# A change to a kernel

A Trainium2 kernel in raw Bass for eight cores. Each change is traced through the code before it is run; then its result is given, and at the end why.

## The inputs

From the reference program:

~~~python
kernel_name = 'mk_cond_resid_d1_seqx_r2_9ccacd'
_drawn_inputs = setup_inputs
def setup_inputs(seed: int=0):
    np.random.seed(seed)
    _w = jnp.asarray
    def _rec_inputs():
        import jax
        import jax.numpy as jnp
        _rk = jax.random.key(seed)
        x = -0.000125 + 0.9999 * jax.random.normal(jax.random.fold_in(_rk, 1), (4, 1024, 512), jnp.float32)
        _lenS = 1024 - jax.random.randint(jax.random.fold_in(_rk, 7), (4,), 0, max(1, 1024 // 4) + 1, jnp.int32)
        _lenS2 = 1024 - jax.random.randint(jax.random.fold_in(_rk, 8), (4,), 0, max(1, 1024 // 4) + 1, jnp.int32)
        cond_1024 = 0.00782532 + 1.00527 * jax.random.normal(jax.random.fold_in(_rk, 11), (4, 512), jnp.float32)
        return (x, cond_1024)
    x, cond_1024 = _rec_inputs()
    def _L0_cond_setup():
        import jax, jax.numpy as jnp
        import numpy as np
        NHID = 512
        NHEAD = 16
        HEAD_DIM = 64
        B, L = (8, 2048)
        key = jax.random.key(seed)
        ks = jax.random.split(key, 12)
        s_in = 1.0 / np.sqrt(NHID)
        s_o = 1.0 / np.sqrt(NHEAD * HEAD_DIM)
        return {'x': jax.random.normal(ks[0], (B, L, NHID), dtype=jnp.float32), 'ax': jax.random.normal(ks[1], (B, NHID), dtype=jnp.float32), 'WQ_w': jax.random.normal(ks[2], (NHID, NHEAD * HEAD_DIM), dtype=jnp.float32) * s_in, 'WQ_b': jnp.zeros((NHEAD * HEAD_DIM,), dtype=jnp.float32), 'WK_w': jax.random.normal(ks[3], (NHID, NHEAD * HEAD_DIM), dtype=jnp.float32) * s_in, 'WK_b': jnp.zeros((NHEAD * HEAD_DIM,), dtype=jnp.float32), 'WV_w': jax.random.normal(ks[4], (NHID, NHEAD * HEAD_DIM), dtype=jnp.float32) * s_in, 'WV_b': jnp.zeros((NHEAD * HEAD_DIM,), dtype=jnp.float32), 'WO_w': jax.random.normal(ks[5], (NHEAD * HEAD_DIM, NHID), dtype=jnp.float32) * s_o, 'WO_b': jnp.zeros((NHID,), dtype=jnp.float32)}
    _L0_cond_all = _L0_cond_setup()
    _L0_cond_in = {k: v for k, v in _L0_cond_all.items() if k in ('WQ_w', 'WQ_b', 'WK_w', 'WK_b', 'WV_w', 'WV_b', 'WO_w', 'WO_b')}
    del _L0_cond_all
    return {'x': x, 'cond_1024': cond_1024, 'L0_cond_WQ_w': _L0_cond_in['WQ_w'], 'L0_cond_WQ_b': _L0_cond_in['WQ_b'], 'L0_cond_WK_w': _L0_cond_in['WK_w'], 'L0_cond_WK_b': _L0_cond_in['WK_b'], 'L0_cond_WV_w': _L0_cond_in['WV_w'], 'L0_cond_WV_b': _L0_cond_in['WV_b'], 'L0_cond_WO_w': _L0_cond_in['WO_w'], 'L0_cond_WO_b': _L0_cond_in['WO_b']}
def setup_inputs(seed=0):
    import zlib
    import numpy as np
    out = dict(_drawn_inputs(seed))
    spreads = {'L0_cond_WQ_b': (0.0, 0.1),
     'L0_cond_WK_b': (0.0, 0.1),
     'L0_cond_WV_b': (0.0, 0.301),
     'L0_cond_WO_b': (0.0, 0.1)}
    factors = {}
    for name, (base, spread) in spreads.items():
        noise = np.random.default_rng([zlib.crc32(name.encode()), seed]).standard_normal(out[name].shape)
        drawn = base * np.exp(spread * noise) if base else spread * noise
        out[name] = jnp.asarray(drawn.astype(out[name].dtype))
    for name, factor in factors.items():
        out[name] = (out[name] * factor).astype(out[name].dtype)
    return out
~~~

## The kernel

This version passes the check below.

~~~python
from contextlib import ExitStack
from itertools import islice
import concourse.bass as bass
from concourse import mybir
F32 = mybir.dt.float32
F32R = mybir.dt.float32r
ALU = mybir.AluOpType
AX = mybir.AxisListType
ACT = mybir.ActivationFunctionType
P = 128
CORES = 8
BATCHES = 4
TOK = 512
HALF = TOK // 2
C = 512
KC = C // P
HEADS = 16
HD = 64
CH = HEADS * HD
NC = CH // P
LANES = P // HEADS
STRIP = 32
GROUPS = P // STRIP
GT = HALF // GROUPS
BANK = 512
TAPS = 3
XCOLS = HALF + 2
SCALE = HD ** -0.5
RING = 8
S_SLOTS = 4
V_SLOTS = 3
PAIRS = 3
VALS = 4
TILES = TOK // P
X_PIECES = (KC, 1)
X_DONE = (0, X_PIECES[0])
WARM = 8
WARM_BETWEEN = 3
ITEMS = [(w, c) for c in range(NC) for w in "kq"] + [("v", c) for c in range(NC)]
ITEMS += [("o", c) for c in range(NC)] + [("x", t) for t in range(TILES)]
ORDER = {item: n for n, item in enumerate(ITEMS)}
SPLIT = [i for i in ITEMS if i[0] in "kqo"]
DVE_LOW = [("q", 0)]
POOL_LOW = [i for i in SPLIT if i not in DVE_LOW]
DVE_SUMS = [(1, NC - 1)]
def build(nc, xT, wts, cond_rows, bo_rows, biases_in, collect_in, spread_in, out):
    with ExitStack() as ctx:
        def sb(name, shape, dt=F32):
            return ctx.enter_context(nc.sbuf_tensor(name, shape, dt))
        def ps(name, shape):
            return ctx.enter_context(nc.psum_tensor(name, shape, F32))
        def sem(name):
            return ctx.enter_context(nc.semaphore(name))
        w_hi = {w: sb(f"w{w}_hi", [P, NC, C], F32R) for w in "kqo"}
        w_lo = {w: sb(f"w{w}_lo", [P, NC, C], F32R) for w in "kqo"}
        raw = sb("raw", [P, RING, C])
        x_raw = sb("x_raw", [P, 2, KC, XCOLS])
        x_hi, x_lo = sb("x_hi", [P, 2, KC, XCOLS], F32R), sb("x_lo", [P, 2, KC, XCOLS], F32R)
        keys = sb("keys", [P, NC, TOK + 2])
        first_score_term = sb("first_score_term", [P, TAPS + 1, HALF])
        score_terms_apart = sb("score_terms_apart", [P, S_SLOTS - 2, TAPS, HALF])
        score_term = [first_score_term[:], score_terms_apart[:, 0], score_terms_apart[:, 1],
                      x_raw[:, 0].rearrange("p k n -> p (k n)")[:, 0:TAPS * HALF].rearrange("p (j n) -> p j n", j=TAPS)]
        value_term = sb("value_term", [P, V_SLOTS, TAPS, HALF])
        peak = sb("peak", [P, GT])
        expd = sb("expd", [P, TAPS + 1, GT])
        norm = sb("norm", [P, GT])
        group_alpha = sb("group_alpha", [P, TAPS, GT])
        pair_value = sb("pair_value", [P, PAIRS, HALF])
        value = sb("value", [P, VALS, HALF])
        att0_hi, att0_lo = sb("att0_hi", [P, NC, HALF], F32R), sb("att0_lo", [P, NC, HALF], F32R)
        att_hi = [att0_hi[:], w_hi["k"].rearrange("p c n -> p (c n)")[:, 0:NC * HALF].rearrange("p (c n) -> p c n", c=NC)]
        att_lo = [att0_lo[:], w_lo["k"].rearrange("p c n -> p (c n)")[:, 0:NC * HALF].rearrange("p (c n) -> p c n", c=NC)]
        cond = sb("cond", [P, C])
        biases = sb("biases", [P, 3, NC])
        bq, bk, bv = (biases[:, n, :] for n in range(3))
        collect = sb("collect", [P, STRIP])
        spread = sb("spread", [P, GROUPS, P])
        neg_bk = sb("neg_bk", [P, NC])
        neg_cond_key = sb("neg_cond_key", [P, NC])
        cond_key = sb("cond_key", [P, NC])
        cond_value = sb("cond_value", [P, NC])
        cond_value_biased = sb("cond_value_biased", [P, NC])
        key_to_value = sb("key_to_value", [P, NC])
        warm = att0_lo[:, 0, 0:P]
        warm_exp = value[:, 0, 0:1]
        ps_k = [ps(f"ps_k{n}", [P, C]) for n in range(2)]
        ps_q = [ps(f"ps_q{n}", [P, C]) for n in range(2)]
        ps_s = ps("ps_s", [P, 2 * C])
        ps_o0 = [ps(f"ps_o{n}", [P, C]) for n in range(2)]
        ps_o = ps_o0 + ps_k
        logits = [ps_o0[h][:, 0:(TAPS + 1) * GT].rearrange("p (j n) -> p j n", j=TAPS + 1) for h in range(2)]
        inverse = [ps_o0[h][:, (TAPS + 1) * GT:(TAPS + 2) * GT] for h in range(2)]
        cond_row = ps_o0[1][:]
        alpha = ps_s[:, 0:TAPS * HALF].rearrange("p (j n) -> p j n", j=TAPS)
        raw_in = [sem(f"raw_in{s}") for s in range(RING)]
        x_in = [[sem(f"x_in{h}{n}") for n in range(2)] for h in range(2)]
        small_in = sem("small_in")
        cond_in = sem("cond_in")
        collect_in_sb = sem("collect_in_sb")
        spread_in_sb = sem("spread_in_sb")
        stored = sem("stored")
        warm_set = sem("warm_set")
        w_hi_ready = sem("w_hi_ready")
        w_low_dve = sem("w_low_dve")
        w_low_pool = sem("w_low_pool")
        x_hi_ready = sem("x_hi_ready")
        x_low_ready = sem("x_low_ready")
        neg_bk_ready = sem("neg_bk_ready")
        neg_cond_ready = sem("neg_cond_ready")
        k_done = sem("k_done")
        q_done = sem("q_done")
        k_ready = sem("k_ready")
        cond_row_ready = sem("cond_row_ready")
        score_term_ready = sem("score_term_ready")
        scores_collected = sem("scores_collected")
        value_term_ready = sem("value_term_ready")
        pair_ready = sem("pair_ready")
        pool_value_ready = sem("pool_value_ready")
        alpha_ready = sem("alpha_ready")
        dve_step = sem("dve_step")
        shifted_ready = sem("shifted_ready")
        exp_ready = sem("exp_ready")
        group_alpha_ready = sem("group_alpha_ready")
        own_value_ready = sem("own_value_ready")
        cond_value_ready = sem("cond_value_ready")
        wv_used = sem("wv_used")
        att_hi_ready = sem("att_hi_ready")
        att_ready = sem("att_ready")
        resid_ready = sem("resid_ready")
        o_done = sem("o_done")
        out_ready = sem("out_ready")
        block = ctx.enter_context(nc.Block())
        HALVES = [(h, c) for h in range(2) for c in range(NC)]
        SEQ = {hc: n for n, hc in enumerate(HALVES)}
        POOL_SUMS = [hc for hc in HALVES if hc not in DVE_SUMS]
        def value_summed(h, c):
            if (h, c) in DVE_SUMS:
                return own_value_ready, DVE_SUMS.index((h, c)) + 1
            return pool_value_ready, POOL_SUMS.index((h, c)) + 1
        def low_done(item):
            if item in POOL_LOW:
                return w_low_pool, POOL_LOW.index(item) + 1
            return w_low_dve, DVE_LOW.index(item) + 1
        def raw_slot(item):
            n = ORDER[item]
            return raw[:, n % RING, :]
        def raw_arrived(item):
            n = ORDER[item]
            return raw_in[n % RING], 16 * (n // RING + 1)
        def window(c, h):
            first = keys[:, c, h * HALF:(h + 1) * HALF]
            return bass.AP(first.tensor, first.offset, [list(first.ap[0]), [1, TAPS], [1, HALF]])
        def x_piece(h, n):
            return slice(n * KC // X_PIECES[h], (n + 1) * KC // X_PIECES[h])
        def each_tap(row, taps=TAPS):
            return row.unsqueeze(1).to_broadcast([P, taps, row.shape[-1]])
        def group(g):
            return slice(g * GT, (g + 1) * GT)
        @block.sync
        def _(sp):
            def load(item):
                n = ORDER[item]
                if n >= RING:
                    before = ITEMS[n - RING]
                    if before[0] == "v":
                        sp.wait_ge(wv_used, before[1] + 1)
                    else:
                        sp.wait_ge(*low_done(before))
                sp.dma_start(raw_slot(item), wts[item[0]][item[1]]).then_inc(raw_in[n % RING], 16)
            def load_x(h, n):
                k = slice(n * KC // 2, (n + 1) * KC // 2)
                sp.dma_start(x_raw[:, h, k, :], xT[h, :, k, :]).then_inc(x_in[h][n], 16)
            load(("k", 0))
            load_x(0, 0)
            load_x(0, 1)
            load(("q", 0))
            sp.dma_start(biases[:], biases_in).then_inc(small_in, 16)
            for item in ITEMS[2:]:
                load(item)
                if item == ("q", NC - 1):
                    load_x(1, 0)
                    load_x(1, 1)
                if item == ("q", 1):
                    sp.dma_start(collect[:], collect_in).then_inc(collect_in_sb, 16)
                if item == ("q", NC - 2):
                    sp.dma_start(cond[:], cond_rows).then_inc(cond_in, 16)
                if item == ("v", 1):
                    sp.dma_start(spread[:], spread_in).then_inc(spread_in_sb, 16)
            for t in range(TILES):
                sp.wait_ge(out_ready, t + 1)
                sp.dma_start(out[t], raw_slot(("x", t))).then_inc(stored, 16)
            sp.wait_ge(stored, 16 * TILES)
        @block.tensor
        def _(pe):
            def three_passes(dst, stat, mov, before=(), chunks=(range(KC),)):
                steps = [(a, b, k) for ks in chunks for a, b in ((0, 0), (0, 1), (1, 0)) for k in ks]
                for a, b, k in steps:
                    for wait in before:
                        if wait[0] == (a, b, k):
                            pe.wait_ge(*wait[1:])
                    mm = pe.matmul(dst, stat[a](k), mov[b](k), start=(a, b, k) == steps[0], stop=(a, b, k) == steps[-1])
                    if len(chunks) > 1 and (a, b, k) == (1, 0, chunks[0][-1]):
                        warm_up(WARM_BETWEEN)
                return mm
            def warm_up(count):
                for _ in range(count):
                    pe.matmul(ps_o[0][:], warm, warm.unsqueeze(1).to_broadcast([P, C // P, P]), start=True, stop=True)
            def weights(w, c):
                return [lambda k, part=part: part[w][:, c, k * P:(k + 1) * P] for part in (w_hi, w_lo)]
            def tokens(h, cols):
                return [lambda k, part=part: part[:, h, k, cols] for part in (x_hi, x_lo)]
            def keys_of(h, c):
                n = SEQ[h, c]
                before = []
                if h == 0:
                    pe.wait_ge(w_hi_ready, SPLIT.index(("k", c)) + 1)
                    before.append(((1, 0, 0), *low_done(("k", c))))
                if n == 0:
                    before += [((0, b, k), ready, k + 1) for b, ready in enumerate((x_hi_ready, x_low_ready))
                               for k in range(KC)]
                if n >= 2:
                    pe.wait_ge(k_ready, n - 1)
                cols = slice(0, XCOLS) if h == 0 else slice(1, HALF + 1)
                dst = ps_k[n % 2][:, 0:XCOLS if h == 0 else HALF]
                chunks = (range(0, KC // 2), range(KC // 2, KC)) if n == 0 else (range(KC),)
                three_passes(dst, weights("k", c), tokens(h, cols), before, chunks).then_inc(k_done, 1)
            def queries_of(h, c):
                n = SEQ[h, c]
                before = []
                if h == 0:
                    pe.wait_ge(w_hi_ready, SPLIT.index(("q", c)) + 1)
                    before.append(((1, 0, 0), *low_done(("q", c))))
                if n >= 2:
                    pe.wait_ge(score_term_ready, n - 1)
                cols = slice(1, HALF + 1) if h == 0 else slice(0, HALF)
                three_passes(ps_q[n % 2][:, 0:HALF], weights("q", c), tokens(h, cols), before).then_inc(q_done, 1)
            def collect_scores(h, c):
                n = SEQ[h, c]
                if n == 0:
                    pe.wait_ge(collect_in_sb, 16)
                if h == 1 and c == 0:
                    pe.wait_ge(wv_used, NC)
                pe.wait_ge(score_term_ready, n + 1)
                src = score_term[n % S_SLOTS]
                taps = TAPS + 1 if c == 0 else TAPS
                for g in range(GROUPS):
                    mm = pe.matmul(logits[h][g * STRIP:(g + 1) * STRIP, 0:taps], collect[:], src[:, 0:taps, group(g)],
                                   start=c == 0, stop=c == NC - 1)
                mm.then_inc(scores_collected, 1)
            def spread_weights(h):
                if h == 0:
                    pe.wait_ge(spread_in_sb, 16)
                else:
                    pe.wait_ge(value_term_ready, NC)
                pe.wait_ge(group_alpha_ready, h + 1)
                for g in range(GROUPS):
                    pe.matmul(alpha[:, 0:2, group(g)], spread[:, g, :], group_alpha[:, 0:2, :], start=True, stop=True)
                for g in range(GROUPS):
                    mm = pe.matmul(alpha[:, 2, group(g)], spread[:, g, :], group_alpha[:, 2, :], start=True, stop=True)
                mm.then_inc(alpha_ready, 1)
            def output_of(h, c, t):
                pe.wait_ge(att_hi_ready, SEQ[h, c] + 1)
                if h == 0 and t == 0:
                    pe.wait_ge(w_hi_ready, SPLIT.index(("o", c)) + 1)
                    pe.wait_ge(*low_done(("o", c)))
                dst = ps_o[2 * h + t][:]
                hi, lo = (part[h][:, c, t * P:(t + 1) * P] for part in (att_hi, att_lo))
                pe.matmul(dst, hi, w_hi["o"][:, c, :], start=c == 0, stop=False)
                pe.matmul(dst, hi, w_lo["o"][:, c, :], start=False, stop=False)
                if t == 0:
                    pe.wait_ge(att_ready, SEQ[h, c] + 1)
                mm = pe.matmul(dst, lo, w_hi["o"][:, c, :], start=False, stop=c == NC - 1)
                if c == NC - 1:
                    mm.then_inc(o_done, 1)
            pe.wait_ge(warm_set, 1)
            warm_up(WARM)
            for c in range(NC):
                keys_of(0, c)
                if c == 4:
                    for cc in range(4):
                        collect_scores(0, cc)
                queries_of(0, c)
            pe.wait_ge(x_low_ready, sum(X_PIECES))
            for c in range(NC):
                keys_of(1, c)
                if c == 0:
                    for cc in range(4, NC):
                        collect_scores(0, cc)
                if c == 4:
                    for cc in range(4):
                        collect_scores(1, cc)
                if c == 7:
                    for cc in range(4, 7):
                        collect_scores(1, cc)
                queries_of(1, c)
                if c == 1:
                    spread_weights(0)
            for c in range(NC):
                output_of(0, c, 0)
                if c == 1:
                    collect_scores(1, NC - 1)
                if c == 5:
                    spread_weights(1)
            for c in range(NC):
                output_of(0, c, 1)
            pe.wait_ge(k_ready, 2 * NC)
            for c in range(NC):
                for t in range(2):
                    output_of(1, c, t)
        @block.scalar
        def _(act):
            def weight_high(item):
                w, c = item
                act.wait_ge(*raw_arrived(item))
                act.activation(w_hi[w][:, c, :], raw_slot(item), ACT.Copy).then_inc(w_hi_ready, 1)
            def x_high(h, n):
                k = x_piece(h, n)
                for part in range(2):
                    if k.start <= part * KC // 2 < k.stop:
                        act.wait_ge(x_in[h][part], 16)
                act.activation(x_hi[:, h, k, :], x_raw[:, h, k, :], ACT.Copy).then_inc(x_hi_ready, 1)
            def keys_out(h, c):
                n = SEQ[h, c]
                act.wait_ge(k_done, n + 1)
                if h == 0:
                    act.activation(neg_cond_key[:, c:c + 1], ps_k[n % 2][:, 0:1], ACT.Copy,
                                   scale=-1.0).then_inc(neg_cond_ready, 1)
                    if c == 0:
                        act.wait_ge(neg_bk_ready, 1)
                    act.activation(keys[:, c, 0:1], ps_k[n % 2][:, 0:1], ACT.Identity, scale=-1.0,
                                   bias=neg_bk[:, c:c + 1])
                    act.wait_ge(neg_cond_ready, c + 1)
                    src, dst = ps_k[n % 2][:, 1:XCOLS], keys[:, c, 1:XCOLS]
                else:
                    src, dst = ps_k[n % 2][:, 0:HALF], keys[:, c, XCOLS:XCOLS + HALF]
                act.activation(dst, src, ACT.Identity, bias=neg_cond_key[:, c:c + 1]).then_inc(k_ready, 1)
            def exp_of(h):
                act.wait_ge(shifted_ready, h + 1)
                act.activation(expd[:], expd[:], ACT.Exp, scale=-SCALE).then_inc(exp_ready, 1)
            def value_high(h, c):
                act.wait_ge(*value_summed(h, c))
                if h == 0 and c == 0:
                    act.wait_ge(cond_value_ready, 1)
                act.activation(att_hi[h][:, c, :], value[:, SEQ[h, c] % VALS, :], ACT.Identity,
                               bias=cond_value_biased[:, c:c + 1]).then_inc(att_hi_ready, 1)
            act.wait_ge(warm_set, 2)
            act.activation(warm_exp, warm_exp, ACT.Exp)
            weight_high(("k", 0))
            for n in range(X_PIECES[0]):
                x_high(0, n)
            ahead = iter(SPLIT[1:])
            for _ in range(3):
                weight_high(next(ahead))
            for c in range(NC):
                keys_out(0, c)
                if c < NC - 2:
                    for _ in range(2):
                        weight_high(next(ahead))
                if c == 4:
                    act.wait_ge(cond_in, 16)
                    act.activation(cond_row, cond[:], ACT.Copy).then_inc(cond_row_ready, 1)
                if c == 5:
                    x_high(1, 0)
            exp_of(0)
            for c in range(NC):
                keys_out(1, c)
                for item in islice(ahead, 2):
                    weight_high(item)
                if c >= 2:
                    value_high(0, c - 2)
            value_high(0, 6)
            exp_of(1)
            value_high(0, 7)
            for c in range(NC):
                value_high(1, c)
        @block.vector
        def _(dve):
            steps = [0]
            def step(ins):
                steps[0] += 1
                ins.then_inc(dve_step, 1)
                return steps[0]
            def weight_low(item):
                w, c = item
                dve.wait_ge(w_hi_ready, SPLIT.index(item) + 1)
                dve.tensor_tensor(w_lo[w][:, c, :], raw_slot(item), w_hi[w][:, c, :].bitcast(F32),
                                  ALU.subtract).then_inc(w_low_dve, 1)
            def x_low(h, n):
                k = x_piece(h, n)
                dve.wait_ge(x_hi_ready, X_DONE[h] + n + 1)
                dve.tensor_tensor(x_lo[:, h, k, :], x_raw[:, h, k, :], x_hi[:, h, k, :].bitcast(F32),
                                  ALU.subtract).then_inc(x_low_ready, 1)
            def score_terms(h, c):
                n = SEQ[h, c]
                if n >= S_SLOTS:
                    dve.wait_ge(scores_collected, n - S_SLOTS + 1)
                dve.wait_ge(q_done, n + 1)
                dve.wait_ge(k_ready, n + 1)
                if n == 0:
                    dve.wait_ge(small_in, 16)
                dve.scalar_tensor_tensor(score_term[n % S_SLOTS][:, 0:TAPS], each_tap(ps_q[n % 2][:, 0:HALF]),
                                         bq[:, c:c + 1], window(c, h), ALU.add, ALU.mult).then_inc(score_term_ready, 1)
            def value_terms(h, c):
                if c == 0:
                    dve.wait_ge(alpha_ready, h + 1)
                n = SEQ[h, c]
                if n >= V_SLOTS:
                    dve.wait_ge(*value_summed(*HALVES[n - V_SLOTS]))
                dve.scalar_tensor_tensor(value_term[:, n % V_SLOTS], window(c, h), key_to_value[:, c:c + 1], alpha,
                                         ALU.add, ALU.mult).then_inc(value_term_ready, 1)
            def own_value(h, c):
                dve.wait_ge(value_term_ready, SEQ[h, c] + 1)
                if SEQ[h, c] >= VALS:
                    dve.wait_ge(att_ready, SEQ[h, c] - VALS + 1)
                dve.tensor_reduce(value[:, SEQ[h, c] % VALS, :], value_term[:, SEQ[h, c] % V_SLOTS].rearrange("p j n -> p n j"), AX.X,
                                  ALU.add).then_inc(own_value_ready, 1)
            def value_low(h, c):
                dve.wait_ge(att_hi_ready, SEQ[h, c] + 1)
                dve.scalar_tensor_tensor(att_lo[h][:, c, :], value[:, SEQ[h, c] % VALS, :],
                                         cond_value_biased[:, c:c + 1], att_hi[h][:, c, :].bitcast(F32),
                                         ALU.add, ALU.subtract).then_inc(att_ready, 1)
            def cond_value_of(c):
                if c == 0:
                    dve.wait_ge(cond_row_ready, 1)
                dve.wait_ge(*raw_arrived(("v", c)))
                dve.scalar_tensor_tensor(raw_slot(("v", c)), raw_slot(("v", c)), 1.0, cond_row, ALU.mult, ALU.mult,
                                         accum_out=cond_value[:, c:c + 1]).then_inc(wv_used, 1)
            def cond_differences():
                dve.wait_ge(wv_used, NC)
                dve.wait_ge(neg_cond_ready, NC)
                dve.tensor_tensor(cond_value_biased[:], cond_value[:], bv, ALU.add).then_inc(cond_value_ready, 1)
                n = step(dve.tensor_tensor(cond_key[:], bk, neg_cond_key[:], ALU.subtract))
                dve.wait_ge(dve_step, n)
                dve.wait_ge(cond_value_ready, 1)
                n = step(dve.tensor_tensor(key_to_value[:], cond_key[:], cond_value_biased[:], ALU.subtract))
                dve.wait_ge(dve_step, n)
            def logits_shifted(h):
                dve.wait_ge(scores_collected, (h + 1) * NC)
                n = step(dve.tensor_reduce(peak[:], logits[h].rearrange("p j n -> p n j"), AX.X, ALU.max))
                dve.wait_ge(dve_step, n)
                dve.scalar_tensor_tensor(expd[:], each_tap(peak[:], TAPS + 1), 0.0, logits[h], ALU.max,
                                         ALU.subtract).then_inc(shifted_ready, 1)
            def softmax_weights(h):
                dve.wait_ge(exp_ready, h + 1)
                n = step(dve.tensor_reduce(norm[:], expd.rearrange("p j n -> p n j"), AX.X, ALU.add))
                dve.wait_ge(dve_step, n)
                n = step(dve.reciprocal(inverse[h], norm[:]))
                dve.wait_ge(dve_step, n)
                dve.tensor_tensor(group_alpha[:], expd[:, 0:TAPS, :], each_tap(inverse[h]),
                                  ALU.mult).then_inc(group_alpha_ready, 1)
            def add_residual(t):
                dve.wait_ge(o_done, t + 1)
                dve.wait_ge(resid_ready, 16)
                dve.tensor_tensor(raw_slot(("x", t)), ps_o[t][:], raw_slot(("x", t)), ALU.add).then_inc(out_ready, 1)
            dve.memset(warm.bitcast(F32), 0.0).then_inc(warm_set, 1)
            dve.memset(warm_exp, 0.0).then_inc(warm_set, 1)
            dve.memset(first_score_term[:, TAPS, :], 0.0).then_inc(warm_set, 1)
            lows = iter(DVE_LOW)
            for n in range(X_PIECES[0]):
                x_low(0, n)
            weight_low(next(lows))
            dve.wait_ge(small_in, 16)
            dve.tensor_scalar(neg_bk[:], bk, -1.0, None, ALU.mult).then_inc(neg_bk_ready, 1)
            for c in range(NC):
                score_terms(0, c)
                if c == 5:
                    x_low(1, 0)
                for cc in {5: (0, 1), 6: (2, 3, 4), 7: (5, 6, 7)}.get(c, ()):
                    cond_value_of(cc)
            cond_differences()
            logits_shifted(0)
            softmax_weights(0)
            score_terms(1, 0)
            value_terms(0, 0)
            score_terms(1, 1)
            value_terms(0, 1)
            value_low(0, 0)
            score_terms(1, 2)
            value_terms(0, 2)
            value_terms(0, 3)
            value_low(0, 1)
            for c in range(3, 7):
                score_terms(1, c)
                value_terms(0, c + 1)
                value_low(0, c - 1)
            score_terms(1, 7)
            value_low(0, 6)
            logits_shifted(1)
            value_low(0, 7)
            softmax_weights(1)
            for c in range(3):
                value_terms(1, c)
            for c in range(3, NC):
                value_low(1, c - 3)
                value_terms(1, c)
            value_low(1, NC - 3)
            own_value(1, NC - 1)
            value_low(1, NC - 2)
            add_residual(0)
            value_low(1, NC - 1)
            add_residual(1)
            add_residual(2)
            add_residual(3)
        @block.gpsimd
        def _(pool):
            def weight_low(item):
                w, c = item
                pool.wait_ge(w_hi_ready, SPLIT.index(item) + 1)
                pool.tensor_tensor(w_lo[w][:, c, :], raw_slot(item), w_hi[w][:, c, :].bitcast(F32),
                                   ALU.subtract).then_inc(w_low_pool, 1)
            def pair_taps(h, c):
                n = POOL_SUMS.index((h, c))
                pool.wait_ge(value_term_ready, SEQ[h, c] + 1)
                own = value_term[:, SEQ[h, c] % V_SLOTS]
                pool.tensor_tensor(pair_value[:, n % PAIRS, :], own[:, 0, :], own[:, 1, :], ALU.add).then_inc(pair_ready, 1)
            def add_value(h, c):
                n, seq = POOL_SUMS.index((h, c)), SEQ[h, c]
                if seq >= VALS:
                    pool.wait_ge(att_ready, seq - VALS + 1)
                pool.wait_ge(pair_ready, n + 1)
                pool.tensor_tensor(value[:, seq % VALS, :], pair_value[:, n % PAIRS, :], value_term[:, seq % V_SLOTS, 2, :],
                                   ALU.add).then_inc(pool_value_ready, 1)
            def add_bias():
                for t in range(TILES):
                    pool.wait_ge(*raw_arrived(("x", t)))
                first = ORDER["x", 0] % RING
                pool.dma_start(raw[:, first:first + TILES, :], bo_rows.unsqueeze(1).to_broadcast([P, TILES, C]),
                               accum_op=ALU.add).then_inc(resid_ready, 16)
            lows = iter(POOL_LOW)
            for _ in range(len(POOL_LOW) - NC):
                weight_low(next(lows))
            for c in range(3):
                weight_low(next(lows))
            for h, c in POOL_SUMS:
                pair_taps(h, c)
                add_value(h, c)
                for item in lows:
                    weight_low(item)
                    break
                if (h, c) == (0, NC - 1):
                    add_bias()
def kernel(**inputs):
    import numpy as np
    import concourse.bacc as bacc
    from concourse import mybir as mb
    from concourse.bass_utils import run_bass_kernel_spmd as run
    x = np.asarray(inputs["x"])
    cond = np.asarray(inputs["cond_1024"])
    def by_lane(w):
        return w.reshape(*w.shape[:-1], HEADS, NC, LANES)
    def projection(name):
        w = by_lane(np.asarray(inputs[name]).reshape(KC, P, CH))
        return w.transpose(3, 1, 0, 2, 4).reshape(NC, P, C)
    def by_channel(w):
        return w.reshape(HEADS, NC, LANES, C).transpose(1, 0, 2, 3).reshape(NC, P, C)
    biases = [by_lane(np.asarray(inputs[f"L0_cond_W{w}_b"])).transpose(0, 2, 1).reshape(P, NC) for w in "QKV"]
    to_head = np.kron(np.eye(HEADS), np.ones((LANES, 1))).astype(np.float32)
    common = {
        "wk": projection("L0_cond_WK_w"),
        "wq": projection("L0_cond_WQ_w"),
        "wo": by_channel(np.asarray(inputs["L0_cond_WO_w"])),
        "wv": by_channel(np.asarray(inputs["L0_cond_WV_w"]).T),
        "bo": np.broadcast_to(np.asarray(inputs["L0_cond_WO_b"]), (P, C)),
        "biases": np.stack(biases, axis=1),
        "collect": np.pad(to_head, ((0, 0), (0, STRIP - HEADS))),
        "spread": np.kron(np.eye(GROUPS), np.pad(to_head.T, ((0, STRIP - HEADS), (0, 0)))).reshape(P, GROUPS, P)
                    .astype(np.float32),
    }
    in_maps = []
    for core in range(CORES):
        b, odd = divmod(core, CORES // BATCHES)
        row = x[b][::-1] if odd else x[b]
        row = row[:TOK + 1]
        halves = [np.concatenate([cond[b][None], row[:HALF + 1]]), np.concatenate([row[HALF:], row[TOK:]])]
        own = {
            "xT": np.stack([part.T.reshape(KC, P, XCOLS).transpose(1, 0, 2) for part in halves]),
            "x": row[:TOK].reshape(TILES, P, C),
            "cond": np.broadcast_to(cond[b], (P, C)),
        }
        in_maps.append({"in_" + k: np.ascontiguousarray(v) for k, v in {**common, **own}.items()})
    nc = bacc.Bacc("TRN2", target_bir_lowering=False, num_devices=1)
    ap = {k[3:]: nc.dram_tensor(k, v.shape, mb.dt.from_np(v.dtype), kind="ExternalInput").ap()
          for k, v in in_maps[0].items()}
    out = nc.dram_tensor("out", (TILES, P, C), mb.dt.float32, kind="ExternalOutput").ap()
    wide = {"k": ap["wk"], "q": ap["wq"], "o": ap["wo"], "v": ap["wv"], "x": ap["x"]}
    build(nc, ap["xT"], wide, ap["cond"], ap["bo"], ap["biases"], ap["collect"], ap["spread"], out)
    got = run(nc, in_maps, core_ids=list(range(CORES)))
    rows = [got.results[core]["out"].reshape(TOK, C) for core in range(CORES)]
    parts = [r[::-1] if core % 2 else r for core, r in enumerate(rows)]
    return np.concatenate(parts).reshape(x.shape)
~~~

## The check

Each version is built for the chip and then run in the instruction-level simulator with its race detector on. The run must end, and the outputs must be finite and agree with the reference within bounds. A version can fail by a data race, a semaphore race, a deadlock, NaN or inf, wrong values, a read of memory that it has not written, or a refusal by the build. The simulator fills memory that was never written with NaN and refuses most reads of bytes that still belong to an earlier tile.

## Change 1, to the kernel above

~~~diff
--- before.py
+++ after.py
@@ -34,14 +34,15 @@
 TILES = TOK // P
 X_PIECES = (KC, 1)
 X_DONE = (0, X_PIECES[0])
-WARM = 8
-WARM_BETWEEN = 3
+WARM = 10
+WARM_BETWEEN = 2
 ITEMS = [(w, c) for c in range(NC) for w in "kq"] + [("v", c) for c in range(NC)]
 ITEMS += [("o", c) for c in range(NC)] + [("x", t) for t in range(TILES)]
 ORDER = {item: n for n, item in enumerate(ITEMS)}
 SPLIT = [i for i in ITEMS if i[0] in "kqo"]
 DVE_LOW = [("q", 0)]
 POOL_LOW = [i for i in SPLIT if i not in DVE_LOW]
+LAST_COLS = (slice(0, C // 2), slice(C // 2, C))
 DVE_SUMS = [(1, NC - 1)]
 def build(nc, xT, wts, cond_rows, bo_rows, biases_in, collect_in, spread_in, out):
     with ExitStack() as ctx:
@@ -65,7 +66,8 @@
         peak = sb("peak", [P, GT])
         expd = sb("expd", [P, TAPS + 1, GT])
         norm = sb("norm", [P, GT])
-        group_alpha = sb("group_alpha", [P, TAPS, GT])
+        whole_alpha = sb("whole_alpha", [P, TAPS, GT])
+        group_alpha = sb("group_alpha", [P, TAPS, GT], F32R)
         pair_value = sb("pair_value", [P, PAIRS, HALF])
         value = sb("value", [P, VALS, HALF])
         att0_hi, att0_lo = sb("att0_hi", [P, NC, HALF], F32R), sb("att0_lo", [P, NC, HALF], F32R)
@@ -74,8 +76,9 @@
         cond = sb("cond", [P, C])
         biases = sb("biases", [P, 3, NC])
         bq, bk, bv = (biases[:, n, :] for n in range(3))
-        collect = sb("collect", [P, STRIP])
-        spread = sb("spread", [P, GROUPS, P])
+        collect = sb("collect", [P, STRIP + 1])
+        low_rows = collect[:, STRIP:STRIP + 1]
+        spread = sb("spread", [P, GROUPS, P], F32R)
         neg_bk = sb("neg_bk", [P, NC])
         neg_cond_key = sb("neg_cond_key", [P, NC])
         cond_key = sb("cond_key", [P, NC])
@@ -91,6 +94,8 @@
         ps_o = ps_o0 + ps_k
         logits = [ps_o0[h][:, 0:(TAPS + 1) * GT].rearrange("p (j n) -> p j n", j=TAPS + 1) for h in range(2)]
         inverse = [ps_o0[h][:, (TAPS + 1) * GT:(TAPS + 2) * GT] for h in range(2)]
+        high_alpha = [ps_o0[h][:, (TAPS + 2) * GT:(2 * TAPS + 2) * GT].rearrange("p (j n) -> p j n", j=TAPS)
+                      for h in range(2)]
         cond_row = ps_o0[1][:]
         alpha = ps_s[:, 0:TAPS * HALF].rearrange("p (j n) -> p j n", j=TAPS)
         raw_in = [sem(f"raw_in{s}") for s in range(RING)]
@@ -173,8 +178,8 @@
                 sp.dma_start(x_raw[:, h, k, :], xT[h, :, k, :]).then_inc(x_in[h][n], 16)
             load(("k", 0))
             load_x(0, 0)
+            load(("q", 0))
             load_x(0, 1)
-            load(("q", 0))
             sp.dma_start(biases[:], biases_in).then_inc(small_in, 16)
             for item in ITEMS[2:]:
                 load(item)
@@ -186,22 +191,24 @@
                 if item == ("q", NC - 2):
                     sp.dma_start(cond[:], cond_rows).then_inc(cond_in, 16)
                 if item == ("v", 1):
-                    sp.dma_start(spread[:], spread_in).then_inc(spread_in_sb, 16)
-            for t in range(TILES):
+                    sp.dma_start(spread[:], spread_in.bitcast(F32R)).then_inc(spread_in_sb, 16)
+            for t in range(TILES - 1):
                 sp.wait_ge(out_ready, t + 1)
                 sp.dma_start(out[t], raw_slot(("x", t))).then_inc(stored, 16)
-            sp.wait_ge(stored, 16 * TILES)
+            for n, cols in enumerate(LAST_COLS):
+                sp.wait_ge(out_ready, TILES + n)
+                sp.dma_start(out[TILES - 1][:, cols], raw_slot(("x", TILES - 1))[:, cols]).then_inc(stored, 16)
+            sp.wait_ge(stored, 16 * (TILES - 1 + len(LAST_COLS)))
         @block.tensor
         def _(pe):
-            def three_passes(dst, stat, mov, before=(), chunks=(range(KC),)):
-                steps = [(a, b, k) for ks in chunks for a, b in ((0, 0), (0, 1), (1, 0)) for k in ks]
-                for a, b, k in steps:
-                    for wait in before:
-                        if wait[0] == (a, b, k):
-                            pe.wait_ge(*wait[1:])
-                    mm = pe.matmul(dst, stat[a](k), mov[b](k), start=(a, b, k) == steps[0], stop=(a, b, k) == steps[-1])
-                    if len(chunks) > 1 and (a, b, k) == (1, 0, chunks[0][-1]):
-                        warm_up(WARM_BETWEEN)
+            def three_passes(dst, stat, mov, before=(), ks=range(KC)):
+                for a, b in ((0, 0), (0, 1), (1, 0)):
+                    for k in ks:
+                        for wait in before:
+                            if wait[0] == (a, b, k):
+                                pe.wait_ge(*wait[1:])
+                        mm = pe.matmul(dst, stat[a](k), mov[b](k), start=(a, b, k) == (0, 0, 0),
+                                       stop=(a, b, k) == (1, 0, KC - 1))
                 return mm
             def warm_up(count):
                 for _ in range(count):
@@ -210,31 +217,34 @@
                 return [lambda k, part=part: part[w][:, c, k * P:(k + 1) * P] for part in (w_hi, w_lo)]
             def tokens(h, cols):
                 return [lambda k, part=part: part[:, h, k, cols] for part in (x_hi, x_lo)]
-            def keys_of(h, c):
+            X_WAITS = [((0, b, k), ready, k + 1) for b, ready in enumerate((x_hi_ready, x_low_ready)) for k in range(KC)]
+            def keys_of(h, c, ks=range(KC)):
                 n = SEQ[h, c]
                 before = []
-                if h == 0:
+                if h == 0 and ks[0] == 0:
                     pe.wait_ge(w_hi_ready, SPLIT.index(("k", c)) + 1)
                     before.append(((1, 0, 0), *low_done(("k", c))))
                 if n == 0:
-                    before += [((0, b, k), ready, k + 1) for b, ready in enumerate((x_hi_ready, x_low_ready))
-                               for k in range(KC)]
+                    before += X_WAITS
                 if n >= 2:
                     pe.wait_ge(k_ready, n - 1)
                 cols = slice(0, XCOLS) if h == 0 else slice(1, HALF + 1)
                 dst = ps_k[n % 2][:, 0:XCOLS if h == 0 else HALF]
-                chunks = (range(0, KC // 2), range(KC // 2, KC)) if n == 0 else (range(KC),)
-                three_passes(dst, weights("k", c), tokens(h, cols), before, chunks).then_inc(k_done, 1)
-            def queries_of(h, c):
+                mm = three_passes(dst, weights("k", c), tokens(h, cols), before, ks)
+                if ks[-1] == KC - 1:
+                    mm.then_inc(k_done, 1)
+            def queries_of(h, c, ks=range(KC)):
                 n = SEQ[h, c]
                 before = []
-                if h == 0:
+                if h == 0 and ks[0] == 0:
                     pe.wait_ge(w_hi_ready, SPLIT.index(("q", c)) + 1)
                     before.append(((1, 0, 0), *low_done(("q", c))))
                 if n >= 2:
                     pe.wait_ge(score_term_ready, n - 1)
                 cols = slice(1, HALF + 1) if h == 0 else slice(0, HALF)
-                three_passes(ps_q[n % 2][:, 0:HALF], weights("q", c), tokens(h, cols), before).then_inc(q_done, 1)
+                mm = three_passes(ps_q[n % 2][:, 0:HALF], weights("q", c), tokens(h, cols), before, ks)
+                if ks[-1] == KC - 1:
+                    mm.then_inc(q_done, 1)
             def collect_scores(h, c):
                 n = SEQ[h, c]
                 if n == 0:
@@ -245,7 +255,7 @@
                 src = score_term[n % S_SLOTS]
                 taps = TAPS + 1 if c == 0 else TAPS
                 for g in range(GROUPS):
-                    mm = pe.matmul(logits[h][g * STRIP:(g + 1) * STRIP, 0:taps], collect[:], src[:, 0:taps, group(g)],
+                    mm = pe.matmul(logits[h][g * STRIP:(g + 1) * STRIP, 0:taps], collect[:, 0:STRIP], src[:, 0:taps, group(g)],
                                    start=c == 0, stop=c == NC - 1)
                 mm.then_inc(scores_collected, 1)
             def spread_weights(h):
@@ -266,16 +276,25 @@
                     pe.wait_ge(*low_done(("o", c)))
                 dst = ps_o[2 * h + t][:]
                 hi, lo = (part[h][:, c, t * P:(t + 1) * P] for part in (att_hi, att_lo))
-                pe.matmul(dst, hi, w_hi["o"][:, c, :], start=c == 0, stop=False)
-                pe.matmul(dst, hi, w_lo["o"][:, c, :], start=False, stop=False)
-                if t == 0:
-                    pe.wait_ge(att_ready, SEQ[h, c] + 1)
-                mm = pe.matmul(dst, lo, w_hi["o"][:, c, :], start=False, stop=c == NC - 1)
-                if c == NC - 1:
-                    mm.then_inc(o_done, 1)
+                last = (h, c, t) == (1, NC - 1, 1)
+                for cols in LAST_COLS if last else (slice(0, C),):
+                    pe.matmul(dst[:, cols], hi, w_hi["o"][:, c, cols], start=c == 0, stop=False)
+                    pe.matmul(dst[:, cols], hi, w_lo["o"][:, c, cols], start=False, stop=False)
+                    if t == 0:
+                        pe.wait_ge(att_ready, SEQ[h, c] + 1)
+                    mm = pe.matmul(dst[:, cols], lo, w_hi["o"][:, c, cols], start=False, stop=c == NC - 1)
+                    if c == NC - 1:
+                        mm.then_inc(o_done, 1)
             pe.wait_ge(warm_set, 1)
             warm_up(WARM)
-            for c in range(NC):
+            first, second = range(KC // 2), range(KC // 2, KC)
+            keys_of(0, 0, first)
+            warm_up(WARM_BETWEEN)
+            queries_of(0, 0, first)
+            warm_up(WARM_BETWEEN)
+            keys_of(0, 0, second)
+            queries_of(0, 0, second)
+            for c in range(1, NC):
                 keys_of(0, c)
                 if c == 4:
                     for cc in range(4):
@@ -300,14 +319,17 @@
                 output_of(0, c, 0)
                 if c == 1:
                     collect_scores(1, NC - 1)
-                if c == 5:
-                    spread_weights(1)
-            for c in range(NC):
+            output_of(0, 0, 1)
+            spread_weights(1)
+            for c in range(1, NC - 3):
                 output_of(0, c, 1)
             pe.wait_ge(k_ready, 2 * NC)
+            fill = {1: NC - 3, 3: NC - 2, 4: NC - 1}
             for c in range(NC):
-                for t in range(2):
-                    output_of(1, c, t)
+                output_of(1, c, 0)
+                output_of(1, c, 1)
+                if c in fill:
+                    output_of(0, fill[c], 1)
         @block.scalar
         def _(act):
             def weight_high(item):
@@ -347,10 +369,13 @@
             act.wait_ge(warm_set, 2)
             act.activation(warm_exp, warm_exp, ACT.Exp)
             weight_high(("k", 0))
-            for n in range(X_PIECES[0]):
-                x_high(0, n)
             ahead = iter(SPLIT[1:])
-            for _ in range(3):
+            x_high(0, 0)
+            x_high(0, 1)
+            weight_high(next(ahead))
+            x_high(0, 2)
+            x_high(0, 3)
+            for _ in range(2):
                 weight_high(next(ahead))
             for c in range(NC):
                 keys_out(0, c)
@@ -447,19 +472,25 @@
                 dve.wait_ge(dve_step, n)
                 n = step(dve.reciprocal(inverse[h], norm[:]))
                 dve.wait_ge(dve_step, n)
-                dve.tensor_tensor(group_alpha[:], expd[:, 0:TAPS, :], each_tap(inverse[h]),
-                                  ALU.mult).then_inc(group_alpha_ready, 1)
-            def add_residual(t):
-                dve.wait_ge(o_done, t + 1)
+                dve.tensor_tensor(high_alpha[h].bitcast(F32R), expd[:, 0:TAPS, :], each_tap(inverse[h]), ALU.mult)
+                n = step(dve.tensor_tensor(whole_alpha[:], expd[:, 0:TAPS, :], each_tap(inverse[h]), ALU.mult))
+                dve.wait_ge(dve_step, n)
+                dve.scalar_tensor_tensor(group_alpha[:], whole_alpha[:], low_rows, high_alpha[h], ALU.mult,
+                                         ALU.subtract).then_inc(group_alpha_ready, 1)
+            def add_residual(t, cols=slice(0, C)):
+                dve.wait_ge(o_done, t + 1 if cols.start == 0 else t + 2)
                 dve.wait_ge(resid_ready, 16)
-                dve.tensor_tensor(raw_slot(("x", t)), ps_o[t][:], raw_slot(("x", t)), ALU.add).then_inc(out_ready, 1)
+                dve.tensor_tensor(raw_slot(("x", t))[:, cols], ps_o[t][:, cols], raw_slot(("x", t))[:, cols],
+                                  ALU.add).then_inc(out_ready, 1)
             dve.memset(warm.bitcast(F32), 0.0).then_inc(warm_set, 1)
             dve.memset(warm_exp, 0.0).then_inc(warm_set, 1)
             dve.memset(first_score_term[:, TAPS, :], 0.0).then_inc(warm_set, 1)
             lows = iter(DVE_LOW)
-            for n in range(X_PIECES[0]):
-                x_low(0, n)
+            x_low(0, 0)
+            x_low(0, 1)
             weight_low(next(lows))
+            x_low(0, 2)
+            x_low(0, 3)
             dve.wait_ge(small_in, 16)
             dve.tensor_scalar(neg_bk[:], bk, -1.0, None, ALU.mult).then_inc(neg_bk_ready, 1)
             for c in range(NC):
@@ -501,7 +532,8 @@
             value_low(1, NC - 1)
             add_residual(1)
             add_residual(2)
-            add_residual(3)
+            for cols in LAST_COLS:
+                add_residual(3, cols)
         @block.gpsimd
         def _(pool):
             def weight_low(item):
@@ -563,8 +595,8 @@
         "wv": by_channel(np.asarray(inputs["L0_cond_WV_w"]).T),
         "bo": np.broadcast_to(np.asarray(inputs["L0_cond_WO_b"]), (P, C)),
         "biases": np.stack(biases, axis=1),
-        "collect": np.pad(to_head, ((0, 0), (0, STRIP - HEADS))),
-        "spread": np.kron(np.eye(GROUPS), np.pad(to_head.T, ((0, STRIP - HEADS), (0, 0)))).reshape(P, GROUPS, P)
+        "collect": np.concatenate([to_head, to_head, np.arange(P)[:, None] // HEADS % 2], axis=1).astype(np.float32),
+        "spread": np.kron(np.eye(GROUPS), np.concatenate([-to_head.T, to_head.T])).reshape(P, GROUPS, P)
                     .astype(np.float32),
     }
     in_maps = []
~~~

### Trace

1. Hunks in diff order.
 - WARM 10, WARM_BETWEEN 2; LAST_COLS = columns 0:256 and 256:512.
 - New `whole_alpha` (SBUF, F32); `group_alpha` and `spread` become F32R; `collect` grows to 33 columns, with `low_rows` the last one.
 - `high_alpha[h]` takes columns 320:512 of `ps_o0[h]`.
 - Load order of `q0` and `x(0,1)` swapped; `spread` DMA bitcast to F32R; last store split in two.
 - `three_passes`, `keys_of` and `queries_of` take `ks`; first keys and queries interleave by halves.
 - `output_of` splits (1,7,1) by columns; `spread_weights(1)` moves behind `output_of(0,0,1)`; three (0,c,1) outputs move into the last loop.
 - ACT and DVE preludes reordered; softmax makes a high and a low part; `add_residual` takes columns; host `collect` and `spread` change.

2. Space. Weights 98304, raw 16384, x 24768, keys 16448, score terms 10240, value terms 9216, peak/expd/norm 1536, alphas 1536, pair and value 7168, att 16384, cond 2048, biases 96, collect 132, spread 2048, six [P,8] tiles 192. The total is 206500 B against about 208 KiB. It fits. `high_alpha` ends at (2*3+2)*64 = 512, the bank's end.

3. Do the interleaved first passes lose a wait? `keys_of(0,0,first)` waits `w_hi_ready` 1, then x_hi_ready 1, 2, x_low_ready 1, 2, and low k0 at (1,0,0). `queries_of(0,0,first)` waits `w_hi_ready` 2 and `w_low_dve` 1, and its x pieces were already waited for. The second keys half waits x_hi_ready 3, 4 and x_low_ready 3, 4; the second queries half follows it. `start` is only at (0,0,0), `stop` only at (1,0,3). ps_k0, ps_q0 and the warm-up bank ps_o0 are different banks, so no start clears another group. Each `k_done`/`q_done` fires once.

4. Can that prelude deadlock? ACT runs k0, x0, x1, q0, x2, x3; `q0` is second in SPLIT, so `w_hi_ready` reaches 2 there. DVE runs x_low 0, 1, then `weight_low(q0)` needing 2, then x_low 2, 3. SP loads q0 ahead of x(0,1) with no wait. The chain moves forward. Raw slots keep their ORDER numbers.

5. Alpha arithmetic. `collect` now yields heads 0-15 twice in each 32-row strip. Rows 0-15 have `low_rows` 0, giving -high, times spread -1 = high. Rows 16-31 give whole - high, times +1. The sum is whole. The matrix kron(eye(4), [32,128]) is [128,512], matching (P,GROUPS,P). All 32 rows of each strip are written, so there is no NaN.

6. Operands of the new DVE ops. The first two multiply `expd` (SBUF) by `inverse[h]` (PSUM), one PSUM tensor each. The third reads `whole_alpha` and `low_rows` from SBUF and `high_alpha` from PSUM, again one. The unincremented write of `high_alpha` sits ahead of the `whole_alpha` op whose `step` is waited for; the Trainium skill's PSUM page states that VectorE's queue is strict FIFO, so the waited-for op is the later one. `low_rows` came by the collect DMA; PE waited on `collect_in_sb` before the first scores, and DVE waits on `scores_collected`. That is ordered.

7. Is the F32R DMA legal? `sp.dma_start(spread[:], spread_in.bitcast(F32R))` is issued on the sync queue. The Trainium skill's "DMA: Bandwidth & Descriptors" says a float32r source is read as float32, so a float32r destination always casts, and that cast belongs to GpSimd. Taken literally, the build could refuse this line. The printed code bitcasts the source so both declared dtypes match; how the builder compares them is not printed. This stays an open risk of H.

8. Moved `spread_weights(1)`. It used to run at c == 5, before every `output_of(0, c, 1)`, and its `pe.wait_ge(group_alpha_ready, h + 1)` (value 2) kept PE off bank `ps_o[1]` until softmax 1 was done. Now `output_of(0, 0, 1)` comes first. Its dst is `ps_o[2*0+1]` = `ps_o0[1]`, all 512 columns, with start=True. That bank also holds `logits[1]`, `inverse[1]` and `high_alpha[1]`.

9. Which wait holds that output? It waits `att_hi_ready` 1 only, as t is 1. Before it, `output_of(0,7,0)` waits `att_ready` 8, set by `value_low(0, 7)`. DVE order is `logits_shifted(1)`, `value_low(0, 7)`, `softmax_weights(1)`. The reads of `logits[1]` are thus covered, since `value_low(0,7)` is behind them. The writes of `inverse[1]` (columns 256:320) and `high_alpha[1]` (320:512), and their reads, come after value 8. No semaphore orders them against the three matmuls of `output_of(0,0,1)`. Both sides are released by the same event and touch the same bytes and bank: a data race, which can also corrupt the softmax weights and the output sum.

10. Do the remaining outputs add anything? `output_of(0, 1..4, 1)` follow the wait for 2. The fills put (0,5,1), (0,6,1), (0,7,1) after c = 1, 3, 4, so every c is covered once. `o_done` runs 1 for (0,7,0), 2 for (0,7,1), 3 for (1,7,0), then 4 and 5 for the split (1,7,1). `add_residual` waits 1, 2, 3, 4, 5. `out_ready` reaches 5 and `stored` 80, as waited. There is no deadlock.

11. The split last output. `mm.then_inc(o_done, 1)` after columns 0:256 releases `add_residual(3)` at `o_done` 4, and DVE reads `ps_o[3][:, 0:256]`. PE goes on writing columns 256:512 of the same 2 KiB bank, same partitions. The Trainium skill's PSUM page says that TensorE writing and VectorE reading one bank and quadrant collide even at disjoint columns. Nothing orders these: a second bank conflict, later in the run.

12. Weighing. The race of step 9 is written into the printed lines on every schedule, with step 11 as a second one of the same kind. The DMA dtype of step 7 would come earlier if the builder rejects it, but that rests on a check not printed. The forecast is a data race, first on bank `ps_o[1]` between `output_of(0, 0, 1)` and `softmax_weights(1)`.

Verdict before the run: it fails with a data race (chance of passing: 4 in 100).

### Result

The version was refused by the build.

~~~text
ValueError: only gpsimd can initiate dmas that cast (dtypes that differ, or float32r to float32r), but attempted to cast in_=AP(tensor=DRamTensorHandle(name='in_spread', shape=VecI64([128, 4, 128]), dtype=dt.float32r, base_partition=0, manual_sbuf_range=None, manual_base_name=None, donated_from=None), offset=0, ap=[[512, 128], [128, 4], [1, 128]], const_val=None, runtime_checks=(), dep_tracking_offset=None) to out=AP(tensor=SBTensorHandle(name='spread', shape=VecI64([128, 4, 128]), dtype=dt.float32r, base_partition=0, manual_sbuf_range=None, manual_base_name=None, donated_from=None), offset=0, ap=[[512, 128], [128, 4], [1, 128]], const_val=None, runtime_checks=(), dep_tracking_offset=None)
  line 619, in kernel: build(nc, ap["xT"], wide, ap["cond"], ap["bo"], ap["biases"], ap["collect"], ap["spread"], out)
  line 165, in build: @block.sync
  line 194, in _: sp.dma_start(spread[:], spread_in.bitcast(F32R)).then_inc(spread_in_sb, 16)
~~~

## Why change 1 failed

Another version passed the same check. Against the failing version (the hunks that bear on the fault; 3 others are left out):

~~~diff
--- before.py
+++ after.py
@@ -85,13 +85,14 @@
         cond_value = sb("cond_value", [P, NC])
         cond_value_biased = sb("cond_value_biased", [P, NC])
         key_to_value = sb("key_to_value", [P, NC])
+        spread_raw = value[:, 2:4, :].rearrange("p v n -> p (v n)").rearrange("p (g n) -> p g n", g=GROUPS)
         warm = att0_lo[:, 0, 0:P]
         warm_exp = value[:, 0, 0:1]
         ps_k = [ps(f"ps_k{n}", [P, C]) for n in range(2)]
         ps_q = [ps(f"ps_q{n}", [P, C]) for n in range(2)]
         ps_s = ps("ps_s", [P, 2 * C])
         ps_o0 = [ps(f"ps_o{n}", [P, C]) for n in range(2)]
-        ps_o = ps_o0 + ps_k
+        ps_o = [ps_o0[0], ps_q[0], ps_k[0], ps_k[1]]
         logits = [ps_o0[h][:, 0:(TAPS + 1) * GT].rearrange("p (j n) -> p j n", j=TAPS + 1) for h in range(2)]
         inverse = [ps_o0[h][:, (TAPS + 1) * GT:(TAPS + 2) * GT] for h in range(2)]
         high_alpha = [ps_o0[h][:, (TAPS + 2) * GT:(2 * TAPS + 2) * GT].rearrange("p (j n) -> p j n", j=TAPS)
@@ -104,6 +105,7 @@
         cond_in = sem("cond_in")
         collect_in_sb = sem("collect_in_sb")
         spread_in_sb = sem("spread_in_sb")
+        spread_ready = sem("spread_ready")
         stored = sem("stored")
         warm_set = sem("warm_set")
         w_hi_ready = sem("w_hi_ready")
@@ -191,7 +193,7 @@
                 if item == ("q", NC - 2):
                     sp.dma_start(cond[:], cond_rows).then_inc(cond_in, 16)
                 if item == ("v", 1):
-                    sp.dma_start(spread[:], spread_in.bitcast(F32R)).then_inc(spread_in_sb, 16)
+                    sp.dma_start(spread_raw, spread_in).then_inc(spread_in_sb, 16)
             for t in range(TILES - 1):
                 sp.wait_ge(out_ready, t + 1)
                 sp.dma_start(out[t], raw_slot(("x", t))).then_inc(stored, 16)
@@ -260,7 +262,7 @@
                 mm.then_inc(scores_collected, 1)
             def spread_weights(h):
                 if h == 0:
-                    pe.wait_ge(spread_in_sb, 16)
+                    pe.wait_ge(spread_ready, 1)
                 else:
                     pe.wait_ge(value_term_ready, NC)
                 pe.wait_ge(group_alpha_ready, h + 1)
@@ -387,6 +388,8 @@
                     act.activation(cond_row, cond[:], ACT.Copy).then_inc(cond_row_ready, 1)
                 if c == 5:
                     x_high(1, 0)
+            act.wait_ge(spread_in_sb, 16)
+            act.activation(spread[:], spread_raw, ACT.Copy).then_inc(spread_ready, 1)
             exp_of(0)
             for c in range(NC):
                 keys_out(1, c)
~~~

The cause is the DMA `sp.dma_start(spread[:], spread_in.bitcast(F32R))`. The change makes `spread` an F32R tile, so that it can stand beside the F32R `group_alpha` in the matmuls of `spread_weights`. It then bitcasts the DRAM source to match.

The message states the deciding rule: only gpsimd may start a DMA that casts, and a cast is "dtypes that differ, or float32r to float32r". Matching the dtypes therefore does not help, because an F32R destination makes the transfer a cast. The Trainium skill's DMA page agrees: a float32r source is read as float32, so a float32r destination always casts, and casts belong to GpSimd. The sync queue is not allowed to issue it.

The repair issues a plain F32 to F32 DMA into `spread_raw`, a view of slots 2 and 3 of `value`. ScalarE then writes the F32R tile with `act.activation(spread[:], spread_raw, ACT.Copy)`, and PE waits for `spread_ready` instead of `spread_in_sb`. This is a cure, since no DMA writes an F32R tile any more.

The borrowed slots are safe. Pool first writes slot 2 after `value_term_ready` 3, which needs `alpha_ready` 1, which PE gives only after `spread_ready` 1.

On a chip. The build refuses this version, so no program exists and nothing reaches a chip.

The trace in hindsight. Step 7 went wrong. It quoted the DMA, stated the rule that "a float32r destination always casts", and then left the point open because "how the builder compares them is not printed". It assumed that a bitcast source with an equal dtype might escape. The quoted rule depends only on the destination, and `spread` is declared F32R, so the refusal followed from printed lines.

Step 12 then ranked a run-time race above it, although a build refusal is met before any access.

Step 6 took the order of `high_alpha` from the wait on the later `whole_alpha` op and the strict FIFO queue. The VectorE page also reports that one intervening VectorE op removes the stale read. The passing version keeps these lines.

The races of steps 9 and 11 were not run. The passing version has neither: `ps_o[1]` becomes `ps_q[0]` behind `pe.wait_ge(score_term_ready, 2 * NC)`, and the split matmul is gone, so `o_done` 4 follows the whole bank. The new bank is in the printed hunks; that wait and the unsplit matmul are in the hunks left out.

To carry over. When a change turns a DMA-loaded tile into float32r, check the issuing engine: a DMA into a float32r destination counts as a cast even from a float32r source, and only gpsimd may start it. Rank a build rule that printed lines already break above any run-time race.
